# A change to a kernel

A Trainium2 kernel in raw Bass. Each change is traced through the code before it is run; then its result is given, and at the end why.

## The inputs

From the reference program:

~~~python
kernel_name = 'mk_xattn_seq_d2_seqx_r4_2eff22'
~~~

The reference program's inputs, by name, type and shape:

~~~text
x: float32 [64, 256, 256]
ctx_1024: float32 [64, 77, 256]
L0_xattn_trans_W: float32 [512, 256]
L0_xattn_trans_b: float32 [256]
L1_xattn_Wq: float32 [3, 256, 256]
L1_xattn_bq: float32 [3, 256]
L1_xattn_Wk: float32 [3, 256, 256]
L1_xattn_bk: float32 [3, 256]
L1_xattn_Wv: float32 [3, 256, 256]
L1_xattn_bv: float32 [3, 256]
L1_xattn_gamma: float32 [3, 256]
L1_xattn_beta: float32 [3, 256]
L1_xattn_Wff: float32 [3, 256, 256]
L1_xattn_bff: float32 [3, 256]
~~~

## The kernel

This version passes the check below.

~~~python
from contextlib import ExitStack
import numpy as np
import concourse.bass as bass
from concourse import mybir
ALU = mybir.AluOpType
ACT = mybir.ActivationFunctionType
AX = mybir.AxisListType
F32 = mybir.dt.float32
F32R = mybir.dt.float32r
BF16 = mybir.dt.bfloat16
P = 128
LAYERS = 3
HEADS = 4
EPS = 1e-8
LEAK = 0.2
COL_BQ, COL_BK, COL_GAMMA, COL_BETA, COL_BFF, COL_BT = 0, 1, 2, 3, 4, 5
HEAD_OF_SLOT = [0, 2, 1, 3]
ISSUE_ORDER = [0, 2, 1, 3]
def build_program(nc, x_t, ctx_t, ctx_n, w_align, w_qkvf, columns, bv_row, identity, out_t):
    batches, D, S = x_t.shape
    T_CTX = ctx_n.shape[1]
    DT = D // P
    ST = S // P
    DH = D // HEADS
    ROUNDS = batches // 2
    CTX_PAD = T_CTX + T_CTX % 2
    VH = DH + 1
    assert D == 2 * P and S == 2 * P and DH == 64 and batches % 2 == 0 and T_CTX < P
    CHAINS = range(2)
    with ExitStack() as ctx:
        def sb(name, shape, dt=F32):
            return ctx.enter_context(nc.sbuf_tensor(name, shape, dt))
        def sb2(name, shape, dt=F32):
            return [sb(f"{name}_{c}", shape, dt) for c in "ab"]
        def sem(name):
            return ctx.enter_context(nc.semaphore(name))
        def sem2(name):
            return [sem(f"{name}_{c}") for c in "ab"]
        stage_w = sb("stage_w", [P, 2, 4, D])
        wa_hi = sb("wa_hi", [P, 2 * DT, D], F32R)
        wa_lo = sb("wa_lo", [P, 2 * DT, D], F32R)
        w_hi = sb("w_hi", [P, LAYERS, 4, DT, D], F32R)
        w_lo = sb("w_lo", [P, LAYERS, 4, DT, D], F32R)
        wk0 = sb("wk0", [P, DT, D])
        cols = sb("cols", [P, 6, LAYERS, DT])
        bq_scaled = sb("bq_scaled", [P, LAYERS, DT])
        ident = sb("ident", [P, P])
        ident_bf = sb("ident_bf", [P, P], BF16)
        ones_f = sb("ones_f", [P, P])
        ones_r = sb("ones_r", [P, P], F32R)
        half = sb("half", [P, ST])
        bv = sb("bv", [P, LAYERS, D])
        bv_hi = sb("bv_hi", [P, LAYERS, D], F32R)
        bv_split = sb("bv_split", [P, LAYERS, D], F32R)
        xt = sb2("xt", [P, DT, S])
        xt_hi = sb2("xt_hi", [P, DT, S], F32R)
        xt_lo = sb2("xt_lo", [P, DT, S], F32R)
        ct = sb2("ct", [P, DT, CTX_PAD])
        ct_hi = sb2("ct_hi", [P, DT, CTX_PAD], F32R)
        ct_lo = sb2("ct_lo", [P, DT, CTX_PAD], F32R)
        cn = sb2("cn", [P, D])
        c_sum = sb2("c_sum", [P, 1])
        align_nmax = sb2("align_nmax", [P, ST])
        align_sum = sb2("align_sum", [P, ST])
        align_rsum = sb2("align_rsum", [P, ST])
        align_e = sb2("align_e", [P, ST, T_CTX])
        align_p = sb2("align_p", [P, ST, T_CTX])
        align_pt = sb2("align_pt", [P, S])
        cw = sb2("cw", [P, D])
        th = sb2("th", [P, DT, S])
        enc_t = sb2("enc_t", [P, DT, S])
        enc_hi = sb2("enc_hi", [P, DT, S], F32R)
        enc_lo = sb2("enc_lo", [P, DT, S], F32R)
        final = sb2("final", [P, DT, S])
        enc_n = sb2("enc_n", [P, ST, D])
        enc_sum = sb2("enc_sum", [P, ST])
        keep_q = sb2("keep_q", [P, ST])
        keep_k = sb2("keep_k", [P, ST])
        keep_bf = sb2("keep_bf", [P, ST], BF16)
        keep_row = sb2("keep_row", [P, S])
        any_keep = sb2("any_keep", [P, 1])
        none_keep = sb2("none_keep", [P, 1])
        keep_v = sb2("keep_v", [P, ST])
        qt = sb2("qt", [P, DT, S])
        kt_raw = sb2("kt_raw", [P, DT, S])
        kt = sb2("kt", [P, DT, S])
        v = sb2("v", [P, ST, HEADS, VH])
        nmax = sb2("nmax", [P, ST, HEADS])
        prob = sb2("prob", [P, ST, HEADS, S])
        prob_t = sb2("prob_t", [P, HEADS, ST, S])
        rsum = sb2("rsum", [P, ST, HEADS])
        rscale = sb2("rscale", [P, ST, HEADS])
        att = sb2("att", [P, ST, D])
        res = sb2("res", [P, ST, D])
        bn = sb2("bn", [P, ST, 6])
        mv = sb2("mv", [P, ST, 2])
        var = sb2("var", [P, ST])
        std = sb2("std", [P, ST])
        std_eps = sb2("std_eps", [P, ST])
        rstd = sb2("rstd", [P, ST])
        z = sb2("z", [P, ST, D])
        ln_t = sb2("ln_t", [P, DT, S])
        ln_hi = sb2("ln_hi", [P, DT, S], F32R)
        ln_lo = sb2("ln_lo", [P, DT, S], F32R)
        ff = sb2("ff", [P, DT, S])
        ps = [ctx.enter_context(nc.psum_tensor(f"ps_{c}", [P, 4, 512], F32)) for c in "ab"]
        const_in = sem("const_in")
        w_in = [sem(f"w_in_{n}") for n in range(2)]
        wk0_in = sem("wk0_in")
        w_split = sem("w_split")
        const_rd = sem("const_rd")
        bias_rd = sem("bias_rd")
        pad_rd = sem("pad_rd")
        batch_in = sem2("batch_in")
        out_sent = sem2("out_sent")
        al_sc_mm, al_cw_mm, al_pt_mm, al_x_mm = (sem2(s) for s in ("al_sc_mm", "al_cw_mm", "al_pt_mm", "al_x_mm"))
        nat_mm, q_mm, k_mm, row_mm = (sem2(s) for s in ("nat_mm", "q_mm", "k_mm", "row_mm"))
        va_mm, vb_mm = (sem2(s) for s in ("va_mm", "vb_mm"))
        sc_mm, pt_mm, av_mm, zt_mm, ff_mm = (sem2(s) for s in ("sc_mm", "pt_mm", "av_mm", "zt_mm", "ff_mm"))
        al_e_rd, cw_rd, th_rd = (sem2(s) for s in ("al_e_rd", "cw_rd", "th_rd"))
        nat_rd, q_rd, kraw_rd, p_rd = (sem2(s) for s in ("nat_rd", "q_rd", "kraw_rd", "p_rd"))
        pta_rd, lnt_rd, u_rd = (sem2(s) for s in ("pta_rd", "lnt_rd", "u_rd"))
        x_split, ct_split, csum_rd = (sem2(s) for s in ("x_split", "ct_split", "csum_rd"))
        al_max_rd, al_rs_rd, al_p_rd, al_pt_rd = (sem2(s) for s in ("al_max_rd", "al_rs_rd", "al_p_rd", "al_pt_rd"))
        keepq_rd, keepk_rd, row_rd, none_rd = (sem2(s) for s in ("keepq_rd", "keepk_rd", "row_rd", "none_rd"))
        keepv_rd, vcol_rd, max_rd, ptd_rd = (sem2(s) for s in ("keepv_rd", "vcol_rd", "max_rd", "ptd_rd"))
        rsum_rd, rscale_rd, att_rd, res_rd, bn_rd = (sem2(s) for s in ("rsum_rd", "rscale_rd", "att_rd", "res_rd", "bn_rd"))
        va_rd, vb_rd = (sem2(s) for s in ("va_rd", "vb_rd"))
        mv_rd, var_rd, stde_rd, rstd_rd, z_rd = (sem2(s) for s in ("mv_rd", "var_rd", "stde_rd", "rstd_rd", "z_rd"))
        lnhi_rd, ffl_rd, enc_rd, enchi_rd, final_rd = (sem2(s) for s in ("lnhi_rd", "ffl_rd", "enc_rd", "enchi_rd", "final_rd"))
        lnlo_rd, enclo_rd = (sem2(s) for s in ("lnlo_rd", "enclo_rd"))
        k_rd = [sem2(f"k{m}_rd") for m in range(DT)]
        std_rd = sem2("std_rd")
        def nth(it, l, j=1, per=1):
            return it * (LAYERS * per) + (l * per + j)
        def nth_vb(it, l):
            return it * (LAYERS - 1) + l
        def key_blocks(l):
            return [(0, T_CTX)] if l == 0 else [(s * P, P) for s in range(ST)]
        def bank2(c, b):
            return ps[c][:, b].rearrange("p (m s) -> p m s", m=2)
        BANK_Q, BANK_NATURAL, BANK_ROW = 0, 2, 3
        BANK_K = [[1, 1]] + [[1, 2]] * (LAYERS - 1)
        BANK_VA, BANK_VB, BANK_ZT, BANK_FF = 3, 0, 0, 3
        BANK_OF_TURN = [1, 2, 0, 3]
        BANK_MIX = 1
        BANK_AL_SCORES, BANK_AL_CW = 1, 2
        BANK_AL_X = [0, 3]
        def run_steps(fori, do):
            A, B = 0, 1
            def tail(c, l, it):
                return dict(first=["spread"], keys=["center"], scores_a=["norm", "norm_parts"], values_b=["feed"], turn_a=["leak_a"],
                            turn_b=["leak_b", "encode"]), c, l, it
            def align(c, it):
                return dict(keys=["align_split"], scores_a=["align_scores"], values_b=["align_turn"],
                            turn_a=["align_out"], turn_b=["align_encode"]), c, 0, it
            def attention(c, l, it, *between):
                head = ["natural", "queries", "keys", "values_a"] if l else ["keys", "values_a", "natural", "queries"]
                def others(name):
                    for places, c2, l2, it2 in between:
                        for other in places.get(name, []):
                            do(other, c2, it2, l2)
                for name in head + ["scores_a", "scores_b", "values_b", "turn_a", "turn_b", "mix"]:
                    do(name, c, it, l)
                    if name == head[0]:
                        others("first")
                    others(name)
            def alone(*groups):
                for places, c, l, it in groups:
                    for names in places.values():
                        for name in names:
                            do(name, c, it, l)
            def chain_round(it_b, it_a, first, last):
                attention(A, 0, it_a, *([] if first else [tail(B, 0, it_b)]))
                if first:
                    alone(tail(A, 0, it_a))
                else:
                    attention(B, 1, it_b, tail(A, 0, it_a))
                attention(A, 1, it_a, *([] if first else [tail(B, 1, it_b)]))
                if first:
                    alone(tail(A, 1, it_a))
                else:
                    attention(B, 2, it_b, tail(A, 1, it_a))
                attention(A, 2, it_a, *([align(B, it_a)] if first else [tail(B, 2, it_b), align(B, it_a)]))
                attention(B, 0, it_a, *([tail(A, 2, it_a)] if last else [tail(A, 2, it_a), align(A, it_a + 1)]))
            alone(align(A, 0))
            chain_round(None, 0, True, False)
            with fori(0, ROUNDS - 2) as it:
                chain_round(it, it + 1, False, False)
            chain_round(ROUNDS - 2, ROUNDS - 1, False, True)
            alone(tail(B, 0, ROUNDS - 1))
            for l in (1, 2):
                attention(B, l, ROUNDS - 1)
                alone(tail(B, l, ROUNDS - 1))
        block = ctx.enter_context(nc.Block())
        W_LOADS = 1 + LAYERS
        @block.sync
        def _(sp):
            def load(c, b):
                sp.dma_start(xt[c][:], x_t[b].rearrange("(k p) s -> p k s", p=P)).then_inc(batch_in[c], 16)
                sp.dma_start(ct[c][:, :, 0:T_CTX], ctx_t[b].rearrange("(k p) s -> p k s", p=P)).then_inc(batch_in[c], 16)
                sp.dma_start(cn[c][0:T_CTX, :], ctx_n[b]).then_inc(batch_in[c], 16)
            sp.dma_start(cols[:], columns).then_inc(const_in, 16)
            sp.dma_start(ident[:], identity).then_inc(const_in, 16)
            sp.dma_start(bv[0:1], bv_row).then_inc(const_in, 16)
            sp.dma_start(bv[32:33], bv_row).then_inc(const_in, 16)
            sp.dma_start(stage_w[:, 0], w_align.rearrange("(k p) n -> p k n", p=P)).then_inc(w_in[0], 16)
            for c in CHAINS:
                load(c, c)
            n = 1
            for l in range(LAYERS):
                for pair in range(2):
                    if n >= 2:
                        sp.wait_ge(w_split, 2 * (n - 1))
                    sp.dma_start(stage_w[:, n % 2].rearrange("p (w k) n -> p w k n", w=2),
                                 w_qkvf[l, 2 * pair:2 * pair + 2].rearrange("w (k p) n -> p w k n", p=P)).then_inc(w_in[n % 2], 16)
                    n += 1
            sp.dma_start(wk0[:], w_qkvf[0, 1].rearrange("(k p) n -> p k n", p=P)).then_inc(wk0_in, 16)
            def next_batch(c, it):
                sp.wait_ge(enc_rd[c], nth(it, 0, DT, DT))
                sp.wait_ge(k_mm[c], nth(it, 0, DT, DT))
                sp.wait_ge(va_mm[c], nth(it, 0))
                load(c, (it + 1) * 2 + c)
            def store(c, it):
                sp.wait_ge(final_rd[c], DT * it + DT)
                sp.dma_start(out_t[it * 2 + c].rearrange("(k p) s -> p k s", p=P), final[c][:]).then_inc(out_sent[c], 16)
            A, B = CHAINS
            next_batch(A, 0)
            store(A, 0)
            next_batch(B, 0)
            with sp.Fori(0, ROUNDS - 2) as it:
                next_batch(A, it + 1)
                store(B, it)
                store(A, it + 1)
                next_batch(B, it + 1)
            store(B, ROUNDS - 2)
            store(A, ROUNDS - 1)
            store(B, ROUNDS - 1)
            for c in CHAINS:
                sp.wait_ge(out_sent[c], 16 * ROUNDS)
        @block.tensor
        def _(pe):
            def three(out, a_hi, a_lo, b_hi, b_lo, first, last):
                pe.matmul(out, a_hi, b_hi, start=first, stop=False)
                pe.matmul(out, a_hi, b_lo, start=False, stop=False)
                return pe.matmul(out, a_lo, b_hi, start=False, stop=last)
            def project(out, l, w, m, hi, lo):
                for k in range(DT):
                    mm = three(out[:, m, :], w_hi[:, l, w, k, m * P:(m + 1) * P], w_lo[:, l, w, k, m * P:(m + 1) * P],
                               hi[:, k, :], lo[:, k, :], k == 0, k == DT - 1)
                return mm
            def align_scores(c, it, l):
                pe.wait_ge(batch_in[c], it * 48 + 48)
                pe.wait_ge(att_rd[c], nth(it, 0, 0, ST))
                for s in range(ST):
                    for k in range(DT):
                        mm = pe.matmul(ps[c][:, BANK_AL_SCORES, s * P:s * P + T_CTX], xt[c][:, k, s * P:(s + 1) * P],
                                       ct[c][:, k, 0:T_CTX], start=k == 0, stop=k == DT - 1)
                mm.then_inc(al_sc_mm[c], 1)
                pe.wait_ge(ct_split[c], 2 * it + 2)
                for k in range(DT):
                    mm = three(ps[c][0:T_CTX, BANK_AL_CW, 0:D], ct_hi[c][:, k, 0:T_CTX], ct_lo[c][:, k, 0:T_CTX],
                               wa_hi[:, DT + k, :], wa_lo[:, DT + k, :], k == 0, k == DT - 1)
                mm.then_inc(al_cw_mm[c], 1)
            def align_turn(c, it, l):
                pe.wait_ge(al_p_rd[c], it + 1)
                for s in range(ST):
                    mm = pe.transpose(ps[c][0:T_CTX, BANK_AL_SCORES, s * P:(s + 1) * P], align_p[c][:, s, :], ident[:])
                mm.then_inc(al_pt_mm[c], 1)
            def align_out(c, it, l):
                pe.wait_ge(x_split[c], 2 * it + 2)
                pe.wait_ge(lnt_rd[c], nth(it, 0, 0, DT))
                pe.wait_ge(u_rd[c], nth(it, 0, 0))
                for m in range(DT):
                    for k in range(DT):
                        three(ps[c][:, BANK_AL_X[m], 0:S], wa_hi[:, k, m * P:(m + 1) * P], wa_lo[:, k, m * P:(m + 1) * P],
                              xt_hi[c][:, k, :], xt_lo[c][:, k, :], k == 0, False)
                pe.wait_ge(al_pt_rd[c], it + 1)
                pe.wait_ge(cw_rd[c], it + 1)
                for m in range(DT):
                    pe.matmul(ps[c][:, BANK_AL_X[m], 0:S], cw[c][0:T_CTX, m * P:(m + 1) * P], align_pt[c][0:T_CTX, :],
                              start=False, stop=True).then_inc(al_x_mm[c], 1)
            def natural(c, it, l):
                pe.wait_ge(enc_rd[c], nth(it, l, DT, DT))
                if l == 0:
                    pe.wait_ge(cw_rd[c], it + 1)
                else:
                    pe.wait_ge(att_rd[c], nth(it, l, 0, ST))
                for s in range(ST):
                    for m in range(DT):
                        mm = pe.transpose(bank2(c, BANK_NATURAL)[:, s, m * P:(m + 1) * P], enc_t[c][:, m, s * P:(s + 1) * P], ident[:])
                mm.then_inc(nat_mm[c], 1)
            def queries(c, it, l):
                pe.wait_ge(enchi_rd[c], nth(it, l, DT, DT))
                pe.wait_ge(enclo_rd[c], nth(it, l, DT, DT))
                if l > 0:
                    pe.wait_ge(lnt_rd[c], nth(it, l, 0, DT))
                for m in range(DT):
                    mm = project(bank2(c, BANK_Q), l, 0, m, enc_hi[c], enc_lo[c])
                mm.then_inc(q_mm[c], 1)
            def keys(c, it, l):
                def row():
                    if l == 0:
                        pe.wait_ge(th_rd[c], DT * it + DT)
                    else:
                        pe.wait_ge(u_rd[c], nth(it, l, 0))
                    pe.wait_ge(keepk_rd[c], 2 * nth(it, l))
                    for b, (t, n) in enumerate(key_blocks(l)):
                        mm = pe.matmul(ps[c][:, BANK_ROW, t:t + n], keep_bf[c][0:n, b:b + 1].broadcast_to([n, P]), ident_bf[0:n, 0:n],
                                       start=True, stop=True)
                    mm.then_inc(row_mm[c], 1)
                if l == 0:
                    pe.wait_ge(al_pt_rd[c], it + 1)
                    for m in range(DT):
                        for k in range(DT):
                            mm = pe.matmul(bank2(c, BANK_K[l][m])[:, m, 0:T_CTX], wk0[:, k, m * P:(m + 1) * P], ct[c][:, k, 0:T_CTX],
                                           start=k == 0, stop=k == DT - 1)
                        mm.then_inc(k_mm[c], 1)
                    row()
                else:
                    project(bank2(c, BANK_K[l][0]), l, 1, 0, enc_hi[c], enc_lo[c]).then_inc(k_mm[c], 1)
                    row()
                    pe.wait_ge(nat_rd[c], nth(it, l))
                    project(bank2(c, BANK_K[l][1]), l, 1, 1, enc_hi[c], enc_lo[c]).then_inc(k_mm[c], 1)
            def value_block(c, l, b, bank, half_of_bank):
                t, n = key_blocks(l)[b]
                a_hi, a_lo = (ct_hi, ct_lo) if l == 0 else (enc_hi, enc_lo)
                out = bank2(c, bank)[0:n, half_of_bank, :]
                for k in range(DT):
                    three(out, a_hi[c][:, k, t:t + n], a_lo[c][:, k, t:t + n], w_hi[:, l, 2, k, :], w_lo[:, l, 2, k, :],
                          k == 0, False)
                return pe.matmul(out, ones_r[:, 0:n], bv_split[:, l, :], start=False, stop=True)
            def values_a(c, it, l):
                pe.wait_ge(row_rd[c], nth(it, l))
                value_block(c, l, 0, BANK_VA, 0).then_inc(va_mm[c], 1)
            def values_b(c, it, l):
                if l > 0:
                    pe.wait_ge(p_rd[c], nth(it, l, 2, 2 * HEADS))
                    value_block(c, l, 1, BANK_VB, 0).then_inc(vb_mm[c], 1)
            def scores(c, it, l, s):
                n = T_CTX if l == 0 else S
                for j in ISSUE_ORDER:
                    h = HEAD_OF_SLOT[j]
                    if s == 0 and h % 2 == 0:
                        pe.wait_ge(q_rd[c], nth(it, l, h // 2 + 1, DT))
                        pe.wait_ge(k_rd[h // 2][c], nth(it, l))
                    rows = slice(DH * (h % 2), DH * (h % 2) + DH)
                    mm = pe.matmul(bank2(c, 2 * s + j // 2)[:, j % 2, 0:n], qt[c][rows, h // 2, s * P:(s + 1) * P],
                                   kt[c][rows, h // 2, 0:n], start=True, stop=True)
                    if j % 2 == 1:
                        mm.then_inc(sc_mm[c], 1)
            def scores_a(c, it, l):
                pe.wait_ge(q_rd[c], nth(it, l, DT, DT))
                pe.wait_ge(kraw_rd[c], nth(it, l, 1, DT))
                scores(c, it, l, 0)
            def scores_b(c, it, l):
                pe.wait_ge(nat_rd[c], nth(it, l))
                pe.wait_ge(kraw_rd[c], nth(it, l, DT, DT))
                pe.wait_ge(va_rd[c], nth(it, l))
                scores(c, it, l, 1)
            def turn(c, it, l, slots):
                for j in slots:
                    pe.wait_ge(p_rd[c], nth(it, l, HEADS + j + 1, 2 * HEADS))
                    if BANK_OF_TURN[j] == BANK_VB and l > 0:
                        pe.wait_ge(vb_rd[c], nth_vb(it, l))
                    for b, (t, n) in enumerate(key_blocks(l)):
                        for s in range(ST):
                            mm = pe.transpose(bank2(c, BANK_OF_TURN[j])[0:n, b, s * P:(s + 1) * P], prob[c][:, s, j, t:t + n], ident[:])
                    mm.then_inc(pt_mm[c], 1)
            def turn_a(c, it, l):
                turn(c, it, l, (0, 1))
            def turn_b(c, it, l):
                turn(c, it, l, (2, 3))
            def mix(c, it, l):
                pe.wait_ge(vcol_rd[c], nth(it, l))
                pe.wait_ge(va_rd[c], nth(it, l))
                if l > 0:
                    pe.wait_ge(vb_rd[c], nth_vb(it, l))
                blocks = key_blocks(l)
                for s in range(ST):
                    for j in range(HEADS):
                        h = HEAD_OF_SLOT[j]
                        if s == 0:
                            pe.wait_ge((pta_rd, ptd_rd)[j % 2][c], nth(it, l, j // 2 + 1, 2))
                        for b, (t, n) in enumerate(blocks):
                            mm = pe.matmul(ps[c][:, BANK_MIX + s, h * VH:(h + 1) * VH], prob_t[c][0:n, j, b, s * P:(s + 1) * P],
                                           v[c][0:n, b, h, :], start=b == 0, stop=b == len(blocks) - 1)
                    mm.then_inc(av_mm[c], 1)
            def norm(c, it, l):
                for s in range(ST):
                    pe.wait_ge(z_rd[c], nth(it, l, s + 1, ST))
                    for m in range(DT):
                        mm = pe.transpose(bank2(c, BANK_ZT)[:, m, s * P:(s + 1) * P], z[c][:, s, m * P:(m + 1) * P], ident[:])
                mm.then_inc(zt_mm[c], 1)
            def feed(c, it, l):
                pe.wait_ge(lnhi_rd[c], nth(it, l, DT, DT))
                pe.wait_ge(lnlo_rd[c], nth(it, l, DT, DT))
                for m in range(DT):
                    mm = project(bank2(c, BANK_FF), l, 3, m, ln_hi[c], ln_lo[c])
                mm.then_inc(ff_mm[c], 1)
            steps = dict(align_scores=align_scores, align_turn=align_turn, align_out=align_out,
                         natural=natural, queries=queries, keys=keys, values_a=values_a, values_b=values_b, scores_a=scores_a,
                         scores_b=scores_b, turn_a=turn_a, turn_b=turn_b, mix=mix,
                         norm=norm, feed=feed)
            pe.wait_ge(const_in, 64)
            pe.wait_ge(const_rd, 4)
            pe.wait_ge(bias_rd, 3)
            pe.wait_ge(w_split, 2 * (1 + 2 * LAYERS))
            pe.wait_ge(wk0_in, 16)
            run_steps(pe.Fori, lambda name, c, it, l: steps[name](c, it, l) if name in steps else None)
        @block.scalar
        def _(act):
            def col(kind, l, m):
                return cols[:, kind, l, m:m + 1]
            def align_scores(c, it, l):
                act.wait_ge(al_max_rd[c], it + 1)
                for s in range(ST):
                    act.activation(align_e[c][:, s, :], ps[c][:, BANK_AL_SCORES, s * P:s * P + T_CTX], ACT.Exp,
                                   bias=align_nmax[c][:, s:s + 1], accum_out=align_sum[c][:, s:s + 1]).then_inc(al_e_rd[c], 1)
                act.wait_ge(al_cw_mm[c], it + 1)
                act.activation(cw[c][0:T_CTX, :], ps[c][0:T_CTX, BANK_AL_CW, 0:D], ACT.Copy).then_inc(cw_rd[c], 1)
            def enc_high(c, it, l):
                for m in range(DT):
                    act.wait_ge(enc_rd[c], nth(it, l, m + 1, DT))
                    act.activation(enc_hi[c][:, m, :], enc_t[c][:, m, :], ACT.Copy).then_inc(enchi_rd[c], 1)
            def align_out(c, it, l):
                for m in range(DT):
                    act.wait_ge(al_x_mm[c], DT * it + m + 1)
                    act.activation(th[c][:, m, :], ps[c][:, BANK_AL_X[m], 0:S], ACT.Tanh, bias=col(COL_BT, 0, m)).then_inc(th_rd[c], 1)
            def align_encode(c, it, l):
                enc_high(c, it, 0)
            def natural(c, it, l):
                act.wait_ge(nat_mm[c], nth(it, l))
                for s in range(ST):
                    ins = act.activation(enc_n[c][:, s, :], bank2(c, BANK_NATURAL)[:, s, :], ACT.Copy, accum_out=enc_sum[c][:, s:s + 1])
                ins.then_inc(nat_rd[c], 1)
            def queries(c, it, l):
                for m in range(DT):
                    act.wait_ge(q_mm[c], nth(it, l))
                    act.activation(qt[c][:, m, :], bank2(c, BANK_Q)[:, m, :], ACT.Relu, bias=bq_scaled[:, l, m:m + 1],
                                   scale=float(DH) ** -0.5).then_inc(q_rd[c], 1)
            def keys(c, it, l):
                n = T_CTX if l == 0 else S
                act.wait_ge(row_mm[c], nth(it, l))
                for m in range(DT):
                    act.wait_ge(k_rd[m][c], nth(it, l, 0))
                act.activation(keep_row[c][:, 0:n], ps[c][:, BANK_ROW, 0:n], ACT.Copy, accum_out=any_keep[c][:]).then_inc(row_rd[c], 1)
                for m in range(DT):
                    act.wait_ge(k_mm[c], nth(it, l, m + 1 if l else DT, DT))
                    act.activation(kt_raw[c][:, m, 0:n], bank2(c, BANK_K[l][m])[:, m, 0:n], ACT.Relu, bias=col(COL_BK, l, m)
                                   ).then_inc(kraw_rd[c], 1)
            def values_a(c, it, l):
                n = key_blocks(l)[0][1]
                act.wait_ge(keepv_rd[c], nth(it, l))
                act.wait_ge(va_mm[c], nth(it, l))
                act.activation(v[c][0:n, 0, :, 0:DH], bank2(c, BANK_VA)[0:n, 0, :].rearrange("p (h d) -> p h d", h=HEADS), ACT.Relu,
                               scale=keep_v[c][0:n, 0:1]).then_inc(va_rd[c], 1)
            def exps(c, it, l, s, slots):
                n = T_CTX if l == 0 else S
                for j in slots:
                    if j % 2 == 0:
                        act.wait_ge(max_rd[c], nth(it, l, 2 * s + j // 2 + 1, 2 * ST))
                    act.activation(prob[c][:, s, j, 0:n], bank2(c, 2 * s + j // 2)[:, j % 2, 0:n], ACT.Exp,
                                   bias=nmax[c][:, s, j:j + 1]).then_inc(p_rd[c], 1)
            def scores_a(c, it, l):
                exps(c, it, l, 0, (0,))
            def scores_b(c, it, l):
                exps(c, it, l, 0, (1, 2, 3))
            def values_b(c, it, l):
                exps(c, it, l, 1, range(HEADS))
            def turn(c, it, l, j):
                n, nb = (T_CTX, 1) if l == 0 else (P, ST)
                act.wait_ge(pt_mm[c], nth(it, l, j + 1, HEADS))
                act.activation(prob_t[c][0:n, j, 0:nb, :], bank2(c, BANK_OF_TURN[j])[0:n, 0:nb, :], ACT.Copy).then_inc(pta_rd[c], 1)
            def turn_a(c, it, l):
                turn(c, it, l, 0)
            def turn_b(c, it, l):
                turn(c, it, l, 2)
            def norm(c, it, l):
                act.wait_ge(zt_mm[c], nth(it, l))
                for m in range(DT):
                    act.activation(ln_t[c][:, m, :], bank2(c, BANK_ZT)[:, m, :], ACT.Identity, bias=col(COL_BETA, l, m),
                                   scale=col(COL_GAMMA, l, m)).then_inc(lnt_rd[c], 1)
            def encode(c, it, l):
                if l < LAYERS - 1:
                    enc_high(c, it, l + 1)
            def align_split(c, it, l):
                act.wait_ge(batch_in[c], it * 48 + 48)
                act.wait_ge(al_x_mm[c], DT * it)
                act.activation(xt_hi[c][:], xt[c][:], ACT.Copy).then_inc(x_split[c], 1)
            def feed(c, it, l):
                act.wait_ge(ff_mm[c], nth(it, l))
                for m in range(DT):
                    ins = act.activation(ff[c][:, m, :], bank2(c, BANK_FF)[:, m, :], ACT.Identity, bias=col(COL_BFF, l, m))
                ins.then_inc(u_rd[c], 1)
            steps = dict(align_split=align_split, align_scores=align_scores, align_out=align_out, align_encode=align_encode, natural=natural, keys=keys, queries=queries,
                         values_a=values_a, scores_a=scores_a, scores_b=scores_b, values_b=values_b, turn_a=turn_a, turn_b=turn_b, norm=norm, feed=feed, encode=encode)
            act.wait_ge(const_in, 64)
            act.wait_ge(const_rd, 4)
            run_steps(act.Fori, lambda name, c, it, l: steps[name](c, it, l) if name in steps else None)
        @block.gpsimd
        def _(pool):
            def spread(c, it, l):
                pool.wait_ge(var_rd[c], nth(it, l, 2, ST))
                pool.tensor_tensor(std[c][:], var[c][:], half[:], ALU.pow).then_inc(std_rd[c], 1)
            def align_split(c, it, l):
                pool.wait_ge(x_split[c], 2 * it + 1)
                pool.tensor_tensor(xt_lo[c][:], xt[c][:], xt_hi[c][:].bitcast(F32), ALU.subtract).then_inc(x_split[c], 1)
            def keys(c, it, l):
                n = T_CTX if l == 0 else S
                pool.wait_ge(kraw_rd[c], nth(it, l, 2, DT))
                pool.wait_ge(row_rd[c], nth(it, l))
                pool.tensor_tensor(kt[c][:, 1, 0:n], kt_raw[c][:, 1, 0:n], keep_row[c][:, 0:n], ALU.mult).then_inc(k_rd[1][c], 1)
            def enc_low(c, it, l):
                for m in range(DT):
                    pool.wait_ge(enchi_rd[c], nth(it, l, m + 1, DT))
                    pool.tensor_tensor(enc_lo[c][:, m, :], enc_t[c][:, m, :], enc_hi[c][:, m, :].bitcast(F32), ALU.subtract
                                       ).then_inc(enclo_rd[c], 1)
            def encode(c, it, l):
                last = l == LAYERS - 1
                if last:
                    pool.wait_ge(out_sent[c], 16 * it)
                for m in range(DT):
                    pool.wait_ge(ffl_rd[c], nth(it, l, m + 1, DT))
                    pool.tensor_tensor((final if last else enc_t)[c][:, m, :], ff[c][:, m, :], ln_t[c][:, m, :], ALU.add
                                       ).then_inc((final_rd if last else enc_rd)[c], 1)
                if not last:
                    enc_low(c, it, l + 1)
            def align_out(c, it, l):
                for m in range(DT):
                    pool.wait_ge(th_rd[c], DT * it + m + 1)
                    pool.tensor_tensor(enc_t[c][:, m, :], th[c][:, m, :], xt[c][:, m, :], ALU.add).then_inc(enc_rd[c], 1)
            def align_encode(c, it, l):
                enc_low(c, it, 0)
            pool.wait_ge(const_rd, 4)
            steps = dict(keys=keys, spread=spread, encode=encode, align_split=align_split, align_out=align_out, align_encode=align_encode)
            run_steps(pool.Fori, lambda name, c, it, l: steps[name](c, it, l) if name in steps else None)
        @block.vector
        def _(dve):
            dve.memset(ones_f[:], 1.0).then_inc(bias_rd, 1)
            dve.memset(half[:], 0.5).then_inc(const_rd, 1)
            for c in CHAINS:
                dve.memset(ct_hi[c][:].bitcast(F32), 0.0).then_inc(pad_rd, 1)
                dve.memset(ct_lo[c][:].bitcast(F32), 0.0).then_inc(pad_rd, 1)
            dve.memset(bv_split[:].bitcast(F32), 0.0).then_inc(pad_rd, 1)
            dve.wait_ge(const_in, 64)
            dve.tensor_copy(ident_bf[:], ident[:]).then_inc(const_rd, 1)
            dve.tensor_scalar(bq_scaled[:], cols[:, COL_BQ], float(DH) ** -0.5, None, ALU.mult).then_inc(const_rd, 1)
            dve.wait_ge(bias_rd, 1)
            dve.tensor_copy(ones_r[:], ones_f[:]).then_inc(const_rd, 1)
            dve.tensor_copy(bv_hi[32:33], bv[32:33]).then_inc(pad_rd, 1)
            dve.wait_ge(pad_rd, 6)
            dve.tensor_copy(bv_split[0:1], bv[0:1]).then_inc(bias_rd, 1)
            dve.tensor_tensor(bv_split[32:33], bv[32:33], bv_hi[32:33].bitcast(F32), ALU.subtract).then_inc(bias_rd, 1)
            dests = [(wa_hi[:], wa_lo[:])]
            for l in range(LAYERS):
                for pair in range(2):
                    dests.append(tuple(w[:, l, 2 * pair:2 * pair + 2].rearrange("p w k n -> p (w k) n") for w in (w_hi, w_lo)))
            for n, (hi, lo) in enumerate(dests):
                dve.wait_ge(w_in[n % 2], 16 * (n // 2 + 1))
                dve.tensor_copy(hi, stage_w[:, n % 2]).then_inc(w_split, 1)
                dve.wait_ge(w_split, 2 * n + 1)
                dve.tensor_tensor(lo, stage_w[:, n % 2], hi.bitcast(F32), ALU.subtract).then_inc(w_split, 1)
            def align_split(c, it, l):
                dve.wait_ge(batch_in[c], it * 48 + 48)
                dve.wait_ge(pad_rd, 6)
                dve.wait_ge(va_mm[c], nth(it, 0, 0))
                dve.tensor_copy(ct_hi[c][:, :, 0:T_CTX], ct[c][:, :, 0:T_CTX]).then_inc(ct_split[c], 1)
                dve.tensor_reduce(c_sum[c][0:T_CTX], cn[c][0:T_CTX, :], AX.X, ALU.add).then_inc(csum_rd[c], 1)
                dve.wait_ge(ct_split[c], 2 * it + 1)
                dve.tensor_tensor(ct_lo[c][:, :, 0:T_CTX], ct[c][:, :, 0:T_CTX], ct_hi[c][:, :, 0:T_CTX].bitcast(F32),
                                  ALU.subtract).then_inc(ct_split[c], 1)
                dve.wait_ge(csum_rd[c], it + 1)
                for out in (keep_bf, keep_k):
                    dve.tensor_scalar(out[c][0:T_CTX, 0:1], c_sum[c][0:T_CTX], 0.0, None, ALU.not_equal).then_inc(keepk_rd[c], 1)
            def align_scores(c, it, l):
                dve.wait_ge(al_sc_mm[c], it + 1)
                dve.tensor_reduce(align_nmax[c][:], ps[c][:, BANK_AL_SCORES, 0:S].rearrange("p (s t) -> p s t", s=ST)[:, :, 0:T_CTX], AX.X,
                                  ALU.max, negate=True).then_inc(al_max_rd[c], 1)
                dve.wait_ge(al_e_rd[c], 2 * it + 2)
                dve.reciprocal(align_rsum[c][:], align_sum[c][:]).then_inc(al_rs_rd[c], 1)
                dve.wait_ge(al_rs_rd[c], it + 1)
                dve.tensor_tensor(align_p[c][:], align_e[c][:], align_rsum[c][:].unsqueeze(2).broadcast_to([P, ST, T_CTX]),
                                  ALU.mult).then_inc(al_p_rd[c], 1)
            def align_turn(c, it, l):
                dve.wait_ge(al_pt_mm[c], it + 1)
                dve.tensor_copy(align_pt[c][0:T_CTX, :], ps[c][0:T_CTX, BANK_AL_SCORES, 0:S]).then_inc(al_pt_rd[c], 1)
            def natural(c, it, l):
                dve.wait_ge(nat_rd[c], nth(it, l))
                if l > 0:
                    for out in (keep_bf, keep_k):
                        dve.tensor_scalar(out[c][:], enc_sum[c][:], 0.0, None, ALU.not_equal).then_inc(keepk_rd[c], 1)
                dve.tensor_scalar(keep_q[c][:], enc_sum[c][:], 0.0, None, ALU.not_equal).then_inc(keepq_rd[c], 1)
            def keys(c, it, l):
                n, nb, keys = (T_CTX, 1, T_CTX) if l == 0 else (P, ST, S)
                dve.wait_ge(keepk_rd[c], 2 * nth(it, l))
                dve.wait_ge(row_rd[c], nth(it, l))
                dve.tensor_scalar(none_keep[c][:], any_keep[c][:], 0.0, None, ALU.is_equal).then_inc(none_rd[c], 1)
                dve.wait_ge(kraw_rd[c], nth(it, l, 1, DT))
                dve.tensor_tensor(kt[c][:, 0, 0:keys], kt_raw[c][:, 0, 0:keys], keep_row[c][:, 0:keys], ALU.mult).then_inc(k_rd[0][c], 1)
                dve.wait_ge(none_rd[c], nth(it, l))
                dve.tensor_scalar(keep_v[c][0:n, 0:nb], keep_k[c][0:n, 0:nb], none_keep[c][0:n, 0:1], None,
                                  ALU.max).then_inc(keepv_rd[c], 1)
                dve.wait_ge(keepv_rd[c], nth(it, l))
                dve.tensor_copy(v[c][0:n, 0:nb, :, DH], keep_v[c][0:n, 0:nb].unsqueeze(2).broadcast_to([n, nb, HEADS])
                                ).then_inc(vcol_rd[c], 1)
            def maxes(c, it, l, bank):
                n = T_CTX if l == 0 else S
                dve.wait_ge(sc_mm[c], nth(it, l, bank + 1, 2 * ST))
                dve.tensor_reduce(nmax[c][:, bank // 2, 2 * (bank % 2):2 * (bank % 2) + 2], bank2(c, bank)[:, :, 0:n],
                                  AX.X, ALU.max, negate=True).then_inc(max_rd[c], 1)
            def scores_a(c, it, l):
                maxes(c, it, l, 0)
                maxes(c, it, l, 1)
            def scores_b(c, it, l):
                maxes(c, it, l, 2)
            def values_b(c, it, l):
                maxes(c, it, l, 3)
                if l > 0:
                    dve.wait_ge(vb_mm[c], nth_vb(it, l))
                    dve.tensor_scalar(v[c][:, 1, :, 0:DH], bank2(c, BANK_VB)[:, 0, :].rearrange("p (h d) -> p h d", h=HEADS),
                                      keep_v[c][:, 1:2], 0.0, ALU.mult, ALU.max).then_inc(vb_rd[c], 1)
            def turn(c, it, l, j):
                n, nb = (T_CTX, 1) if l == 0 else (P, ST)
                dve.wait_ge(pt_mm[c], nth(it, l, j + 1, HEADS))
                dve.tensor_copy(prob_t[c][0:n, j, 0:nb, :], bank2(c, BANK_OF_TURN[j])[0:n, 0:nb, :]).then_inc(ptd_rd[c], 1)
            def turn_a(c, it, l):
                turn(c, it, l, 1)
            def turn_b(c, it, l):
                turn(c, it, l, 3)
            def stats(c, it, l, s):
                dve.wait_ge(res_rd[c], nth(it, l, s + 1, ST))
                dve.bn_stats(bn[c][:, s, :], res[c][:, s, :]).then_inc(bn_rd[c], 1)
            def variance(c, it, l, s):
                dve.wait_ge(mv_rd[c], nth(it, l, s + 1, ST))
                dve.tensor_scalar(var[c][:, s:s + 1], mv[c][:, s, 1:2], D / (D - 1.0), None, ALU.mult).then_inc(var_rd[c], 1)
            def mix(c, it, l):
                att_h = att[c][:].rearrange("p s (h d) -> p s h d", h=HEADS)
                def scale_mix(s):
                    o = ps[c][:, BANK_MIX + s, 0:HEADS * VH].rearrange("p (h d) -> p h d", h=HEADS)
                    dve.wait_ge(av_mm[c], nth(it, l, s + 1, ST))
                    dve.reciprocal(rsum[c][:, s], o[:, :, DH]).then_inc(rsum_rd[c], 1)
                    dve.wait_ge(rsum_rd[c], nth(it, l, s + 1, ST))
                    dve.tensor_scalar(rscale[c][:, s], rsum[c][:, s], keep_q[c][:, s:s + 1], None, ALU.mult).then_inc(rscale_rd[c], 1)
                    dve.wait_ge(rscale_rd[c], nth(it, l, s + 1, ST))
                    dve.tensor_tensor(att_h[:, s], o[:, :, 0:DH], rscale[c][:, s].unsqueeze(2).broadcast_to([P, HEADS, DH]),
                                      ALU.mult).then_inc(att_rd[c], 1)
                def add_input(s):
                    dve.wait_ge(att_rd[c], nth(it, l, s + 1, ST))
                    dve.tensor_tensor(res[c][:, s, :], att[c][:, s, :], enc_n[c][:, s, :], ALU.add).then_inc(res_rd[c], 1)
                dve.wait_ge(keepq_rd[c], nth(it, l))
                scale_mix(0)
                add_input(0)
                stats(c, it, l, 0)
                scale_mix(1)
                dve.wait_ge(bn_rd[c], nth(it, l, 1, ST))
                add_input(1)
                dve.bn_aggr(mv[c][:, 0, :], bn[c][:, 0, :]).then_inc(mv_rd[c], 1)
            def spread(c, it, l):
                stats(c, it, l, 1)
                dve.wait_ge(bn_rd[c], nth(it, l, 2, ST))
                variance(c, it, l, 0)
                dve.bn_aggr(mv[c][:, 1, :], bn[c][:, 1, :]).then_inc(mv_rd[c], 1)
                variance(c, it, l, 1)
            def center(c, it, l):
                dve.wait_ge(std_rd[c], nth(it, l))
                dve.tensor_scalar(std_eps[c][:], std[c][:], EPS, None, ALU.add).then_inc(stde_rd[c], 1)
                dve.wait_ge(stde_rd[c], nth(it, l))
                dve.reciprocal(rstd[c][:], std_eps[c][:]).then_inc(rstd_rd[c], 1)
                dve.wait_ge(rstd_rd[c], nth(it, l))
                for s in range(ST):
                    dve.tensor_scalar(z[c][:, s, :], res[c][:, s, :], mv[c][:, s, 0:1], rstd[c][:, s:s + 1], ALU.subtract,
                                      ALU.mult).then_inc(z_rd[c], 1)
            def norm_parts(c, it, l):
                for m in range(DT):
                    dve.wait_ge(lnt_rd[c], nth(it, l, m + 1, DT))
                    dve.tensor_copy(ln_hi[c][:, m, :], ln_t[c][:, m, :]).then_inc(lnhi_rd[c], 1)
                    dve.wait_ge(lnhi_rd[c], nth(it, l, m + 1, DT))
                    dve.tensor_tensor(ln_lo[c][:, m, :], ln_t[c][:, m, :], ln_hi[c][:, m, :].bitcast(F32), ALU.subtract
                                      ).then_inc(lnlo_rd[c], 1)
            def leak(c, it, l, m):
                dve.wait_ge(u_rd[c], nth(it, l))
                dve.scalar_tensor_tensor(ff[c][:, m, :], ff[c][:, m, :], LEAK, ff[c][:, m, :], ALU.mult, ALU.max).then_inc(ffl_rd[c], 1)
            def leak_a(c, it, l):
                leak(c, it, l, 0)
            def leak_b(c, it, l):
                leak(c, it, l, 1)
            steps = dict(align_split=align_split, align_scores=align_scores, align_turn=align_turn,
                         natural=natural, keys=keys, spread=spread, values_b=values_b, scores_a=scores_a,
                         scores_b=scores_b, turn_a=turn_a, turn_b=turn_b, mix=mix,
                         center=center, norm_parts=norm_parts, leak_a=leak_a, leak_b=leak_b)
            run_steps(dve.Fori, lambda name, c, it, l: steps[name](c, it, l) if name in steps else None)
def columns_of(vectors):
    n, layers, d = vectors.shape
    return np.ascontiguousarray(vectors.reshape(n, layers, d // P, P).transpose(3, 0, 1, 2))
def kernel(**inputs):
    import concourse.bacc as bacc
    from concourse.bass_utils import run_bass_kernel_spmd
    a = {k: np.asarray(x) for k, x in inputs.items()}
    bt = a["L0_xattn_trans_b"]
    arrays = {
        "x_t": np.ascontiguousarray(a["x"].transpose(0, 2, 1)),
        "ctx_t": np.ascontiguousarray(a["ctx_1024"].transpose(0, 2, 1)),
        "ctx_n": np.ascontiguousarray(a["ctx_1024"]),
        "w_align": np.ascontiguousarray(a["L0_xattn_trans_W"]),
        "w_qkvf": np.ascontiguousarray(np.stack([a["L1_xattn_Wq"], a["L1_xattn_Wk"], a["L1_xattn_Wv"], a["L1_xattn_Wff"]], 1)),
        "columns": columns_of(np.stack([a["L1_xattn_bq"], a["L1_xattn_bk"], a["L1_xattn_gamma"], a["L1_xattn_beta"],
                                        a["L1_xattn_bff"], np.stack([bt] * LAYERS)])),
        "bv_row": np.ascontiguousarray(a["L1_xattn_bv"][None]),
        "identity": np.eye(P, dtype=np.float32),
    }
    nc = bacc.Bacc("TRN2", target_bir_lowering=False, num_devices=1)
    aps = [nc.dram_tensor(f"in_{n}", x.shape, mybir.dt.from_np(x.dtype), kind="ExternalInput").ap() for n, x in arrays.items()]
    b, s, d = a["x"].shape
    out = nc.dram_tensor("out_t", (b, d, s), F32, kind="ExternalOutput").ap()
    build_program(nc, *aps, out)
    r = run_bass_kernel_spmd(nc, [{f"in_{n}": x for n, x in arrays.items()}], core_ids=[0])
    return np.ascontiguousarray(r.results[0]["out_t"].transpose(0, 2, 1))
~~~

## The check

Each version is built for the chip and then run in the instruction-level simulator with its race detector on. The run must end, and the outputs must be finite and agree with the reference within bounds. A version can fail by a data race, a semaphore race, a deadlock, NaN or inf, wrong values, a read of memory that it has not written, or a refusal by the build. The simulator fills memory that was never written with NaN and refuses most reads of bytes that still belong to an earlier tile.

## Change 1, to the kernel above

~~~diff
--- before.py
+++ after.py
@@ -145,17 +145,19 @@
         BANK_OF_TURN = [1, 2, 0, 3]
         BANK_MIX = 1
         BANK_AL_SCORES, BANK_AL_CW = 1, 2
-        BANK_AL_X = [0, 3]
+        BANK_AL_X = [2, 0]
         def run_steps(fori, do):
             A, B = 0, 1
             def tail(c, l, it):
                 return dict(first=["spread"], keys=["center"], scores_a=["norm", "norm_parts"], values_b=["feed"], turn_a=["leak_a"],
                             turn_b=["leak_b", "encode"]), c, l, it
             def align(c, it):
-                return dict(keys=["align_split"], scores_a=["align_scores"], values_b=["align_turn"],
+                return dict(natural=["align_scores"], values_b=["align_turn"],
                             turn_a=["align_out"], turn_b=["align_encode"]), c, 0, it
+            def split(c, it):
+                return dict(turn_b=["align_split"]), c, 0, it
             def attention(c, l, it, *between):
-                head = ["natural", "queries", "keys", "values_a"] if l else ["keys", "values_a", "natural", "queries"]
+                head = ["natural", "queries", "keys", "values_a"] if l else ["keys", "natural", "queries", "values_a"]
                 def others(name):
                     for places, c2, l2, it2 in between:
                         for other in places.get(name, []):
@@ -176,14 +178,15 @@
                     alone(tail(A, 0, it_a))
                 else:
                     attention(B, 1, it_b, tail(A, 0, it_a))
-                attention(A, 1, it_a, *([] if first else [tail(B, 1, it_b)]))
+                attention(A, 1, it_a, *([split(B, it_a)] if first else [tail(B, 1, it_b), split(B, it_a)]))
                 if first:
                     alone(tail(A, 1, it_a))
                 else:
                     attention(B, 2, it_b, tail(A, 1, it_a))
-                attention(A, 2, it_a, *([align(B, it_a)] if first else [tail(B, 2, it_b), align(B, it_a)]))
+                coming = [] if last else [split(A, it_a + 1)]
+                attention(A, 2, it_a, *([] if first else [tail(B, 2, it_b)]), align(B, it_a), *coming)
                 attention(B, 0, it_a, *([tail(A, 2, it_a)] if last else [tail(A, 2, it_a), align(A, it_a + 1)]))
-            alone(align(A, 0))
+            alone(split(A, 0), align(A, 0))
             chain_round(None, 0, True, False)
             with fori(0, ROUNDS - 2) as it:
                 chain_round(it, it + 1, False, False)
@@ -269,21 +272,21 @@
                 mm.then_inc(al_pt_mm[c], 1)
             def align_out(c, it, l):
                 pe.wait_ge(x_split[c], 2 * it + 2)
-                pe.wait_ge(lnt_rd[c], nth(it, 0, 0, DT))
-                pe.wait_ge(u_rd[c], nth(it, 0, 0))
-                for m in range(DT):
+                pe.wait_ge(cw_rd[c], it + 1)
+                for m in range(DT):
+                    if m == 1:
+                        pe.wait_ge(lnt_rd[c], nth(it, 0, 0, DT))
                     for k in range(DT):
                         three(ps[c][:, BANK_AL_X[m], 0:S], wa_hi[:, k, m * P:(m + 1) * P], wa_lo[:, k, m * P:(m + 1) * P],
                               xt_hi[c][:, k, :], xt_lo[c][:, k, :], k == 0, False)
                 pe.wait_ge(al_pt_rd[c], it + 1)
-                pe.wait_ge(cw_rd[c], it + 1)
                 for m in range(DT):
                     pe.matmul(ps[c][:, BANK_AL_X[m], 0:S], cw[c][0:T_CTX, m * P:(m + 1) * P], align_pt[c][0:T_CTX, :],
                               start=False, stop=True).then_inc(al_x_mm[c], 1)
             def natural(c, it, l):
                 pe.wait_ge(enc_rd[c], nth(it, l, DT, DT))
                 if l == 0:
-                    pe.wait_ge(cw_rd[c], it + 1)
+                    pe.wait_ge(th_rd[c], DT * it + DT)
                 else:
                     pe.wait_ge(att_rd[c], nth(it, l, 0, ST))
                 for s in range(ST):
@@ -300,10 +303,7 @@
                 mm.then_inc(q_mm[c], 1)
             def keys(c, it, l):
                 def row():
-                    if l == 0:
-                        pe.wait_ge(th_rd[c], DT * it + DT)
-                    else:
-                        pe.wait_ge(u_rd[c], nth(it, l, 0))
+                    pe.wait_ge(u_rd[c], nth(it, l, 0))
                     pe.wait_ge(keepk_rd[c], 2 * nth(it, l))
                     for b, (t, n) in enumerate(key_blocks(l)):
                         mm = pe.matmul(ps[c][:, BANK_ROW, t:t + n], keep_bf[c][0:n, b:b + 1].broadcast_to([n, P]), ident_bf[0:n, 0:n],
@@ -570,10 +570,10 @@
                 dve.wait_ge(ct_split[c], 2 * it + 1)
                 dve.tensor_tensor(ct_lo[c][:, :, 0:T_CTX], ct[c][:, :, 0:T_CTX], ct_hi[c][:, :, 0:T_CTX].bitcast(F32),
                                   ALU.subtract).then_inc(ct_split[c], 1)
+            def align_scores(c, it, l):
                 dve.wait_ge(csum_rd[c], it + 1)
                 for out in (keep_bf, keep_k):
                     dve.tensor_scalar(out[c][0:T_CTX, 0:1], c_sum[c][0:T_CTX], 0.0, None, ALU.not_equal).then_inc(keepk_rd[c], 1)
-            def align_scores(c, it, l):
                 dve.wait_ge(al_sc_mm[c], it + 1)
                 dve.tensor_reduce(align_nmax[c][:], ps[c][:, BANK_AL_SCORES, 0:S].rearrange("p (s t) -> p s t", s=ST)[:, :, 0:T_CTX], AX.X,
                                   ALU.max, negate=True).then_inc(al_max_rd[c], 1)
@@ -636,23 +636,30 @@
                 dve.tensor_scalar(var[c][:, s:s + 1], mv[c][:, s, 1:2], D / (D - 1.0), None, ALU.mult).then_inc(var_rd[c], 1)
             def mix(c, it, l):
                 att_h = att[c][:].rearrange("p s (h d) -> p s h d", h=HEADS)
-                def scale_mix(s):
-                    o = ps[c][:, BANK_MIX + s, 0:HEADS * VH].rearrange("p (h d) -> p h d", h=HEADS)
+                def mixed(s):
+                    return ps[c][:, BANK_MIX + s, 0:HEADS * VH].rearrange("p (h d) -> p h d", h=HEADS)
+                def denominators(s):
                     dve.wait_ge(av_mm[c], nth(it, l, s + 1, ST))
-                    dve.reciprocal(rsum[c][:, s], o[:, :, DH]).then_inc(rsum_rd[c], 1)
+                    dve.reciprocal(rsum[c][:, s], mixed(s)[:, :, DH]).then_inc(rsum_rd[c], 1)
+                def factors(s):
                     dve.wait_ge(rsum_rd[c], nth(it, l, s + 1, ST))
                     dve.tensor_scalar(rscale[c][:, s], rsum[c][:, s], keep_q[c][:, s:s + 1], None, ALU.mult).then_inc(rscale_rd[c], 1)
+                def attended(s):
                     dve.wait_ge(rscale_rd[c], nth(it, l, s + 1, ST))
-                    dve.tensor_tensor(att_h[:, s], o[:, :, 0:DH], rscale[c][:, s].unsqueeze(2).broadcast_to([P, HEADS, DH]),
+                    dve.tensor_tensor(att_h[:, s], mixed(s)[:, :, 0:DH], rscale[c][:, s].unsqueeze(2).broadcast_to([P, HEADS, DH]),
                                       ALU.mult).then_inc(att_rd[c], 1)
                 def add_input(s):
                     dve.wait_ge(att_rd[c], nth(it, l, s + 1, ST))
                     dve.tensor_tensor(res[c][:, s, :], att[c][:, s, :], enc_n[c][:, s, :], ALU.add).then_inc(res_rd[c], 1)
+                denominators(0)
                 dve.wait_ge(keepq_rd[c], nth(it, l))
-                scale_mix(0)
+                factors(0)
+                attended(0)
                 add_input(0)
+                denominators(1)
                 stats(c, it, l, 0)
-                scale_mix(1)
+                factors(1)
+                attended(1)
                 dve.wait_ge(bn_rd[c], nth(it, l, 1, ST))
                 add_input(1)
                 dve.bn_aggr(mv[c][:, 0, :], bn[c][:, 0, :]).then_inc(mv_rd[c], 1)
~~~

### Trace

1. Hunks, in the diff's order.
 - `BANK_AL_X` goes from `[0, 3]` to `[2, 0]`.
 - `align` loses `align_split`, and `align_scores` moves to place `natural`. A new `split` puts `align_split` at `turn_b`. The layer-0 head becomes keys, natural, queries, values_a.
 - `chain_round` adds `split(B, it_a)` to `attention(A, 1, it_a)` and `split(A, it_a + 1)` to `attention(A, 2, it_a)`. The opening call becomes `alone(split(A, 0), align(A, 0))`.
 - PE `align_out` drops the `u_rd` wait, puts the `cw_rd` wait first, and waits `lnt_rd` before m=1.
 - PE `natural` at l=0 waits `th_rd` instead of `cw_rd`.
 - PE `keys`/`row` waits `u_rd` for every layer.
 - DVE's `keep_bf`/`keep_k` writes move from `align_split` to `align_scores`.
 - DVE `mix` is cut into `denominators`, `factors`, `attended`, with `denominators(1)` ahead of `stats(0)`.

2. Bank 2 for AL_X[0]. PE writes CW there, ACT reads it and increments `cw_rd`, and `align_out` now opens with `pe.wait_ge(cw_rd[c], it + 1)`. Earlier users of bank 2 in the chain end with mix s=1, read by DVE, and PE `align_scores` waits `att_rd[c]` at `nth(it,0,0,ST)` = 6·it. The next writer, `natural` at l=0, waits `th_rd` at 2·it+2, after both tanh reads. Bank 2 is ordered.

3. Bank 0 for AL_X[1]. Its last earlier user is ZT of layer 2, read by ACT `norm`; the m=1 wait on `lnt_rd` at 6·it covers all three previous layers. The next writer is `queries`, after `natural` on PE, so the `th_rd` wait covers it. Bank 3 is no longer touched by AL_X; row's remaining predecessor there is FF, and `u_rd` at 3·it closes that.

4. New layer-0 head. PE issues keys, natural, queries, values_a. ACT `keys` needs only `row_mm`, `k_mm` and past `k_rd`; DVE `keys` needs `row_rd`, `kraw_rd` and `keepk_rd`. None needs natural of the same layer. `values_a` waits `row_rd` before overwriting bank 3. No cycle arises within the head.

5. Moved keep writes. `row` at l=0 needs `keepk_rd` = 2·(3·it+1). These two increments come in `align_scores`, placed before the chain's layer-0 attention. `keep_bf` was last read by PE in layer 2's row; DVE's layer-2 `keys` waited `row_rd`, which follows `row_mm`, so the overwrite is ordered. `c_sum` is guarded by the `csum_rd` wait, which moved along.

6. DVE `mix`. `denominators(0)` reads bank 1 after `av_mm`; `factors(0)` waits `rsum_rd` and has `keepq_rd` before it. For s=1 the counts are `nth(it,l,2,2)`, with increments still in s order. `add_input` still waits `att_rd`. The reorder closes cleanly.

7. `split`: does DVE `align_split` find its waits satisfied where it now stands? Its unchanged head reads:
 `dve.wait_ge(batch_in[c], it * 48 + 48)`, `dve.wait_ge(pad_rd, 6)`, `dve.wait_ge(va_mm[c], nth(it, 0, 0))`.
 `nth(it,0,0)` is 3·it. `va_mm` gets one increment per layer per iteration, from PE `values_a`. So the split for iteration `it` requires `values_a` of layers 0, 1 and 2 of iteration it−1.

8. First round. `split(A,0)` and `split(B,0)` need 0. `split(A,1)` stands at `turn_b` of `attention(A,2,0)`; its `values_a` came earlier in that attention, so `va_mm[A]` reaches 3. ACT's share waits `al_x_mm` = 2, met by the alignment of iteration 0. Batch 1 of chain A is loaded by `next_batch(A, 0)`, whose waits are layer-0 counts (`enc_rd` 2, `k_mm` 2, `va_mm` 1). That round proceeds, and `attention(B,0,0)` makes `va_mm[B]` = 1.

9. Second round, it_b=0, it_a=1 (first Fori trip). The order is `attention(A,0,1)`, `attention(B,1,0)`, `attention(A,1,1, tail(B,1,0), split(B,1))`, `attention(B,2,0)`. After `attention(B,1,0)`, `va_mm[B]` = 2. At `turn_b` of `attention(A,1,1)` DVE issues A's turn, B's `leak_b`, then `align_split(B,1)`, which waits `va_mm[B]` ≥ 3. The third increment belongs to `values_a(B, 0, 2)` in the attention that follows.

10. Can PE reach that increment without DVE? PE passes A's `turn_b`; mix of A also passes, since `vcol_rd`, `va_rd`, `vb_rd` and the `ptd_rd` counts precede the blocked DVE wait. In `attention(B,2,0)`, `natural` waits `enc_rd[B]` = 6, supplied by Pool `encode` after `leak_b`, which DVE already issued. `queries` passes on `enchi_rd` and `enclo_rd`. Then `keys` issues its first project and enters `row()`: `pe.wait_ge(keepk_rd[c], 2 * nth(it, l))` = 2·3 = 6.

11. Who supplies `keepk_rd[B]` = 6? Layer 0 gave 2, layer 1 gave 2. The last two come from DVE `natural(B, 0, 2)`, which in DVE's program follows `align_split(B,1)` and mix of A. DVE waits on PE's `values_a`, while PE in `keys`, ahead of `values_a`, waits on DVE's `natural`. No other engine increments `va_mm` or `keepk_rd`, so this two-engine cycle cannot open. The Trainium skill's hang page names an unsatisfiable set of semaphore waits as a usual cause of kernel hangs.

12. Could ROUNDS avoid it? `chain_round(ROUNDS - 2, ROUNDS - 1, False, True)` is always issued, and it contains the same split of B. With the 32 rounds here the shape recurs, independent of timing.

13. Weighing. Bank and keep-flag moves closed at their waits, and no race was found before the second round. The certain fault is that `split(B, it_a)` was moved ahead of `attention(B, 2, it_b)` while its DVE wait still demands that attention's `va_mm`. The forecast is a deadlock between DVE and PE in the second round.

Verdict before the run: it deadlocks (chance of passing: 3 in 100).

### Result

The version deadlocked.

~~~text
DeadlockException: Deadlock detected!
simulate(): machine quiescent with 40 timeline(s) still parked — deadlock:
  core 0 I-1220: parked on SemWait { wait: SyncWait { sync_type: semaphore, id: 179, ant_name: Some("keepk_rd_b"), wait_mode: sem_ge_reg, wait_value: None, wait_reg: Some("PE_tmp_1217") }, receive_overhead_ns: 29 }
  core 0 I-3171: parked on SemWait { wait: SyncWait { sync_type: semaphore, id: 127, ant_name: Some("row_mm_b"), wait_mode: sem_ge_reg, wait_value: None, wait_reg: Some("Activa
~~~

## Trying a fix

Steps 9 to 11 found it: I-1220, PE on keepk_rd_b, is layer 2's row(). The repair must let the split precede the last values_a; ct_hi needs only layer 0's readers finished. batch_in carries that, since next_batch waits va_mm before loading, so the DVE wait goes.

~~~diff
--- before.py
+++ after.py
@@ -565,5 +565,4 @@
                 dve.wait_ge(batch_in[c], it * 48 + 48)
                 dve.wait_ge(pad_rd, 6)
-                dve.wait_ge(va_mm[c], nth(it, 0, 0))
                 dve.tensor_copy(ct_hi[c][:, :, 0:T_CTX], ct[c][:, :, 0:T_CTX]).then_inc(ct_split[c], 1)
                 dve.tensor_reduce(c_sum[c][0:T_CTX], cn[c][0:T_CTX, :], AX.X, ALU.add).then_inc(csum_rd[c], 1)
~~~

DVE then waits in the split only for batch_in and pad_rd. The load for iteration 1 of B needs layer-0 counts and the store of A, all reached in the first round. The risk is overwriting ct_hi or ct_lo early, but the load itself follows va_mm of layer 0, which follows every PE reader. A hidden bank or semaphore race remains possible; none shows in the waits. Chance of passing: 88 in 100.

The patched version passed the check.

The run confirms that the deadlock is gone and that the simulator finds no race; it was not run on a chip. The patch cures the fault and keeps the whole change. It gives up the split's own guard: the order now rests on `next_batch`. The forecast's "only for batch_in and pad_rd" is false, since `dve.wait_ge(ct_split[c], 2 * it + 1)` stays, met by DVE's own copy. The printed code shows no second place to mend.

## Why change 1 failed

The rule comes from the code: an in-order queue must not wait on an increment that depends on its own later work. Before the change, `align_split` for B sat in `attention(A, 2, it_a)`, after `attention(B, 2, it_b)`, so the count it asked for was already on its way. A chip would hang too (not run); the Trainium skill's page on debugging hangs lists unsatisfiable waits as a cause.

The trace in hindsight. The forecast was right. Steps 1 and 2 wrongly place the `cw_rd` wait first in `align_out`, where the `x_split` wait still stands before it, which does not change their finding on bank 2. Steps 9 to 11 decided it, and they hold. Step 12's claim that the shape recurs follows from the always-issued last `chain_round`. Steps 2 to 6 concern places that the deadlocked run does not settle by itself; the patched version keeps those edits and passes the simulator.

To carry over. When a step is issued earlier in an interleaved schedule, recount each wait it carries against the increments already queued at the new place, and follow any shortfall to see whether its producer waits on work queued behind that wait.
